# A change to a kernel

A Trainium2 kernel in raw Bass. Each change is traced through the code before it is run; then its result is given, and at the end why.

## The inputs

The reference program's inputs, by name, type and shape:

~~~text
x: float32 [2, 2048, 512]
cond_1024: float32 [2, 512]
L0_cond_Wm: float32 [512, 3072]
L0_cond_bm: float32 [3072]
L0_cond_Lam_re: float32 [128]
L0_cond_Lam_im: float32 [128]
L0_cond_B_re: float32 [128, 512]
L0_cond_B_im: float32 [128, 512]
L0_cond_C_re: float32 [512, 128]
L0_cond_C_im: float32 [512, 128]
L0_cond_D_diag: float32 [512]
L0_cond_log_step: float32 [128]
L0_cond_Wc: float32 [512, 1024]
L0_cond_bc: float32 [1024]
L0_cond_W1: float32 [512, 2048]
L0_cond_b1: float32 [2048]
L0_cond_W2: float32 [2048, 512]
L0_cond_b2: float32 [512]
L1_cond_ln_g: float32 [512]
L1_cond_ln_b: float32 [512]
L1_cond_Wg: float32 [512, 512]
L1_cond_bg: float32 [512]
L1_cond_Wb: float32 [512, 512]
L1_cond_bb: float32 [512]
L1_cond_Wqkv: float32 [1536, 512]
L1_cond_bqkv: float32 [1536]
L1_cond_Wp: float32 [512, 512]
L1_cond_bp: float32 [512]
L1_cond_W1: float32 [2048, 512]
L1_cond_b1: float32 [2048]
L1_cond_W2: float32 [512, 2048]
L1_cond_b2: float32 [512]
~~~

## The kernel

This version passes the check below. Parts that the changes do not touch are left out, as marked.

~~~python
import concourse.bass as bass
from concourse import mybir
from contextlib import ExitStack
B, L, D = 2, 2048, 512
P = 128
KT = D // P
FF = 2048
FT = FF // P
HEADS, HD = 16, 32
HG = P // HD
NG = HEADS // HG
CH = 512
NCH = L // CH
TT = CH // P
# ... lines 15 to 20 left out
AX = mybir.AxisListType
# ... lines 22 to 58 left out
def prep_stage(nc, sb, sem, psum, a, ident, columns, s5, x, wgb, vec_dram):
# ... lines 60 to 91 left out
    def rows(v, n):
        return v.rearrange("(o n d) -> o n d", o=1, n=n)
    with nc.Block() as block:
        @block.sync
        def _(sp):
            sp.dma_start(cond[:, :], a["cond_1024"]).then_inc(ld_cond, 16)
            for n, name in enumerate(("Lam_re", "Lam_im", "log_step")):
                sp.dma_start(lam[:, n:n + 1], a["L0_cond_" + name].rearrange("(p o) -> p o", o=1)).then_inc(ld_ssm, 16)
            for n, name in enumerate(("B_re", "B_im")):
                sp.dma_start(b_in[:, n, :], a["L0_cond_" + name]).then_inc(ld_ssm, 16)
            for n, name in enumerate(("C_re", "C_im")):
# ... lines 103 to 107 left out
            for b in range(B):
                for at, n, name in ((0, 6, "L0_cond_bm"), (6, 2, "L0_cond_bc"), (8, 1, "L1_cond_bg"), (9, 1, "L1_cond_bb")):
                    sp.dma_start(mod[b:b + 1, at:at + n, :], rows(a[name], n)).then_inc(ld_row, 16)
                for at, name in enumerate(("L1_cond_ln_g", "L1_cond_ln_b")):
                    sp.dma_start(ln_gb[b:b + 1, at:at + 1, :], rows(a[name], 1)).then_inc(ld_row, 16)
            sp.dma_start(wc[:, :, :], a["L0_cond_Wc"].rearrange("(k p) n -> p k n", p=P)).then_inc(ld_wc, 16)
            for n, name in enumerate(("Wg", "Wb")):
# ... lines 115 to 132 left out
        def _(pe):
# ... lines 134 to 145 left out
            for group, first in enumerate(range(0, 10, SIDE)):
# ... lines 147 to 183 left out
        def _(act):
            def copy_projections(start, stop):
                for n in range(start, stop):
# ... lines 187 to 189 left out
                    act.activation(sec[:, n % 2, :], projection(n), ACT.Copy).then_inc(sec_copied, 1)
            for n, times in enumerate((2.0, -2.0)):
                act.wait_ge(bc_tp, n + 1)
                act.activation(s5["c_hi"][:, n, :], psum[:, n, :], ACT.Copy, scale=times).then_inc(bc_hi, 1)
            act.wait_ge(cond_tp, 1)
            act.activation(cond_t[:, :, :], psum[:, 6, 0:KT * B].rearrange("p (k b) -> p k b", b=B), ACT.Copy).then_inc(cond_ready, 1)
            copy_projections(0, 4)
            for n in range(2):
                act.wait_ge(bc_tp, 3 + n)
                act.activation(s5["b_hi"][:, :, n * P:(n + 1) * P], psum[:, 2 + n, :].rearrange("p (k s) -> p k s", s=P),
                               ACT.Copy).then_inc(bc_hi, 1)
            copy_projections(4, 8)
            for j in range(2 * KT):
                act.wait_ge(gb_tp, j + 1)
                act.activation(wm[:, j % KT, j // KT * D:(j // KT + 1) * D], psum[:, j % 4, :], ACT.Copy).then_inc(gb_ready, 1)
            copy_projections(8, 10)
            act.wait_ge(col_tp, 1)
            act.activation(columns[:, :, :, :], psum[:, 6, 0:NVC * KT * B].rearrange("p (v k b) -> p v k b", k=KT, b=B),
                           ACT.Copy)
        @block.vector
        def _(dve):
# ... lines 211 to 291 left out
            for n, times in enumerate((2.0, -2.0)):
# ... lines 293 to 325 left out
def s5_stage(nc, sb, sem, psum, a, ident, columns, s5, x, w1_stage, y_first, vec_dram, y_dram):
# ... lines 327 to 349 left out
    TR, BU, CY = 0, 2, 6
# ... lines 351 to 361 left out
    with nc.Block() as block:
        @block.sync
        def _(sp):
# ... lines 365 to 372 left out
            def step(i, b, previous, following, second):
# ... lines 374 to 377 left out
                if following is None:
# ... lines 379 to 381 left out
            for b in range(B):
                sp.sem_inc(y_st[b], 16)
                sp.sem_inc(x_ld[b], 16)
# ... lines 385 to 437 left out
        def _(act):
            act.sem_inc(u_ready, U_FREE)
# ... lines 440 to 443 left out
            def split(i, b):
                c = B * i + b
                for k in range(KT):
# ... lines 447 to 452 left out
                    act.activation(u_hi[b][:, k, :], u[k % 2][:, :], ACT.Copy).then_inc(uhi_ready, 1)
            def step(i, b, previous, following, second):
                c = B * i + b
                for n in range(2):
                    act.wait_ge(state_ready, 2 * c + n + 1)
                    wait_count(act, cy_ready, TT * c)
                    act.activation(s_hi[:, n, :], state[b][:, n, :], ACT.Copy).then_inc(shi_ready, 1)
# ... lines 460 to 468 left out
        def _(dve):
            dve.sem_inc(prod_ready, PROD_FREE)
            dve.sem_inc(gated_ready, GATED_FREE)
# ... lines 472 to 498 left out
            def step(i, b, previous, following, second):
# ... lines 500 to 505 left out
                for n, (v, table) in enumerate(((re, cos), (im, sin), (im, cos), (re, sin))):
# ... lines 507 to 517 left out
                for n, (v, table) in enumerate(((0, cos), (1, sin), (1, cos), (0, sin))):
# ... lines 519 to 535 left out
        def _(pool):
            pool.sem_inc(y_ready, Y_FREE)
# ... lines 538 to 547 left out
            def step(i, b, previous, following, second):
                c = B * i + b
                for n, op in enumerate((ALU.add, ALU.subtract)):
# ... lines 551 to 556 left out
                for n, op in enumerate((ALU.subtract, ALU.add)):
# ... lines 558 to 573 left out
def ffn_stage(nc, sb, sem, psum, a, ident, columns, stage, y_first, vec_dram, y_dram, z_dram):
# ... lines 575 to 603 left out
    ACC, H, TR = 0, 4, 6
# ... lines 605 to 615 left out
    def held(w, p):
        return next((n, pieces.index((w, p))) for n, pieces in enumerate(HELD) if (w, p) in pieces)
# ... lines 618 to 626 left out
        tile, before = held(w, p)
# ... lines 628 to 644 left out
    with nc.Block() as block:
        @block.sync
        def _(sp):
            sp.sem_inc(y_ld[0], 16)
# ... lines 649 to 725 left out
        def _(act):
            act.sem_inc(u_ready, 2)
            act.sem_inc(g_ready, 2)
            act.sem_inc(glo_ready, G_FREE)
            act.sem_inc(down_ready, DOWN_FREE)
            act.sem_inc(acc_ready, ACC_FREE)
            def split_high(w, p):
                wait_loaded(act, w, p)
                act.activation(part(w1_hi, w2_hi, w, p), raw(w, p), ACT.Copy).then_inc(whi_ready, 1)
# ... lines 735 to 745 left out
            def gelu(c, j):
# ... lines 747 to 754 left out
                act.activation(h_hi[j % NH][:, :], g[j % 2], ACT.Copy).then_inc(ghi_ready, 1)
# ... lines 756 to 778 left out
        def _(dve):
            dve.sem_inc(gated_ready, TT)
            dve.sem_inc(z_ready, Z_FREE)
# ... lines 782 to 840 left out
        def _(pool):
            pool.sem_inc(ulo_ready, 2)
# ... lines 843 to 857 left out
            for n, (w, p) in enumerate(POOL[1:]):
# ... lines 859 to 867 left out
def negate_maxima(dve, tiles, turning, before, ready):
    dve.tensor_reduce(tiles["maxima"][:, 0:HG * TT], tiles["part_max"][:, :, :], AX.X, ALU.max).then_inc(turning, 1)
# ... lines 870 to 873 left out
def load_max_rows(sp, queries, neg_rows, signal):
    row = queries[3 * HD:3 * HD + 1, :, :].bitcast(F32).rearrange("o h (t r i) -> o (h t) r i", r=4, i=32)
    for r in range(4):
        sp.dma_start(row[:, :, r, :], neg_rows[32 * r:32 * r + HG * TT, :].bitcast(F32)).then_inc(signal, 16)
def qkv_stage(nc, sb, sem, psum, a, ident, columns, wq, first, z_dram, q_dram, k_dram, v_dram):
    NC = B * NCH
    SEARCH_FROM = NCH + 1
    SEARCHES = -(-HG * TT * NCH // (NC - SEARCH_FROM))
# ... lines 882 to 910 left out
    TR, QK, V = 0, 2, 5
    MX = (TR, TR + 1, 7)
    first_ld, row_ones, clear, max_ready, max_read = (sem(f"first_{n}") for n in ("ld", "ones", "clear", "max_ready", "max_read"))
# ... lines 914 to 924 left out
    def product(j):
        return j // (HG * TT), j // HG % TT, j % HG
    with nc.Block() as block:
        @block.sync
        def _(sp):
            for done, free in [(o, 32) for o in o_st] + [(v, 16) for v in v_st]:
                sp.sem_inc(done, free)
# ... lines 932 to 936 left out
            def step(c, n, nxt, search):
                if isinstance(c, int) and c == NCH:
                    for slot in range(NO):
                        sp.wait_ge(o_st[slot], 32 * ((NM // NO) * NCH + 1))
                    for row, (qp, kp) in enumerate(((0, 0), (0, 1), (1, 0))):
                        rows = slice(row * HD, (row + 1) * HD)
                        for tile, dram, part, tokens in ((first["keys"], k_dram, kp, L), (first["queries"], q_dram, qp, CH)):
                            src = dram.rearrange("e (g h d) t -> e g d h t", h=HG, d=HD)[part, 0, :, :, 0:tokens]
                            sp.dma_start(tile[rows, :, :].bitcast(F32), src).then_inc(first_ld, 16)
                if nxt is not None and not (isinstance(c, int) and c == NC - 2):
                    sp.wait_ge(norm_ready, c + 1)
                    sp.dma_start(z[n][:, :, :], chunk(z_dram, c + 2)).then_inc(z_ld[n], 16)
                for m in range(NM):
                    sp.wait_ge(olo_ready, NM * c + m + 1 + O_FREE)
                    dram = (q_dram, k_dram)[m // KT]
                    for part, tile in enumerate((o_hi[m % NO], o_lo[m % NO])):
# ... lines 953 to 966 left out
        def _(pe):
# ... lines 968 to 989 left out
            def step(c, n, nxt, search):
                todo = [] if search is None else list(range(search, min(search + SEARCHES, HG * TT * NCH)))
                if search == 0:
                    pe.wait_ge(first_ld, 16 * 6)
                def look():
                    if todo:
                        j = todo.pop(0)
                        kc, qt, h = product(j)
                        if j > 2:
                            pe.wait_ge(max_read, j - 2)
                        nc.tensor.matmul(psum[:, MX[j % 3], :], first["queries"][0:3 * HD, h, qt * P:(qt + 1) * P],
                                         first["keys"][0:3 * HD, h, kc * CH:(kc + 1) * CH], start=True, stop=True).then_inc(max_ready, 1)
# ... lines 1002 to 1012 left out
                if nxt is not None:
                    if search is not None:
                        pe.wait_ge(max_read, search + SEARCHES)
# ... lines 1016 to 1027 left out
        def _(act):
            act.sem_inc(u_ready, U_FREE)
            act.sem_inc(v_copied, V_FREE)
# ... lines 1031 to 1039 left out
            def step(c, n, nxt, search):
                for m in range(NM):
                    if m == NM // 2 and nxt is not None:
# ... lines 1043 to 1046 left out
                if nxt is not None:
                    scale(c + 1)
                for t in range(TT):
                    act.wait_ge(v_ready, TT * c + t + 1)
                    act.wait_ge(v_st[t % 2], 16 * ((TT // 2) * c + t // 2 + 1))
                    act.activation(v_out[t % 2][:, :], psum[:, V + t % 2, :], ACT.Copy).then_inc(v_copied, 1)
            for n in range(3 * KT):
# ... lines 1054 to 1057 left out
                act.activation(wt_hi[:, k, j * D:(j + 1) * D], psum[:, n % 6, :], ACT.Copy).then_inc(whi_ready, 1)
# ... lines 1059 to 1062 left out
        def _(dve):
# ... lines 1064 to 1069 left out
            for j in range(3):
                dve.tensor_copy(b_sorted[:, j * D:(j + 1) * D], b_nat[:, :].rearrange("o (c j) -> o j c", j=3)[:, j, :]).then_inc(consts, 1)
            dve.wait_ge(consts, 7)
            dve.tensor_copy(bv_parts[0:1, :], b_sorted[:, 2 * D:3 * D]).then_inc(consts, 1)
            dve.wait_ge(consts, 8)
            dve.tensor_tensor(bv_parts[32:33, :], b_sorted[:, 2 * D:3 * D], bv_parts[0:1, :].bitcast(F32), ALU.subtract).then_inc(consts, 1)
            def moments(c, n):
                dve.wait_ge(z_ld[n], 16 * (c // 2 + 1))
                ln_moments(dve, z[n], stats, mean2, var, diff, stat, MOMENT_STEPS * c)
            def normalise(c, n):
                dve.wait_ge(root_ready, c + 1)
                ln_inverse(dve, root, mean2, var, inv, off, ln_chain, INVERSE_STEPS * c)
                dve.wait_ge(ln_chain, INVERSE_STEPS * (c + 1))
                wait_count(dve, tr_ready, KT * c)
                for t in range(TT):
                    nrm = dve.tensor_scalar(norm[:, t, :], z[n][:, t, :], inv[:, t:t + 1], off[:, t:t + 1], ALU.mult, ALU.add)
                nrm.then_inc(norm_ready, 1)
            def split(c, n):
                for k in range(KT):
                    dve.wait_ge(u_ready, KT * c + k + 1 + U_FREE)
                    dve.tensor_copy(u_hi[n][:, k, :], u[k % 2][:, :]).then_inc(uhi_ready, 1)
            def step(c, n, nxt, search):
                todo = [] if search is None else list(range(search, min(search + SEARCHES, HG * TT * NCH)))
                def find(number):
                    for _ in range(min(number, len(todo))):
                        j = todo.pop(0)
                        kc, qt, h = product(j)
                        at = h * TT + qt
                        dve.wait_ge(max_ready, j + 1)
                        dve.tensor_reduce(first["part_max"][:, at, kc:kc + 1], psum[:, MX[j % 3], :], AX.X, ALU.max).then_inc(max_read, 1)
                for m in range(NM):
                    if nxt is not None and m == 2:
                        moments(c + 1, nxt)
                    if nxt is not None and m == 5:
                        normalise(c + 1, nxt)
                    find(PER_TILE)
                    dve.wait_ge(ohi_ready, NM * c + m + 1)
                    dve.scalar_tensor_tensor(out=o_lo[m % NO][:, :], in0=psum[:, QK + m % 3, :], scalar=b_col[:, m:m + 1],
                                             in1=o_hi[m % NO][:, :].bitcast(F32), op0=ALU.add, op1=ALU.subtract).then_inc(olo_ready, 1)
                if nxt is not None:
                    split(c + 1, nxt)
            dve.sem_inc(olo_ready, O_FREE)
            dve.memset(first["maxima"][:, :], 0.0).then_inc(clear, 1)
            for n in range(3 * KT):
                j, k = divmod(n, KT)
                if n == KT:
                    moments(0, 0)
                    normalise(0, 0)
                dve.wait_ge(whi_ready, n + 1)
                dve.tensor_tensor(wt_lo[:, k, j * D:(j + 1) * D], psum[:, n % 6, :], wt_hi[:, k, j * D:(j + 1) * D].bitcast(F32),
                                  ALU.subtract).then_inc(wlo_ready, 1)
            dve.wait_ge(b_tp, 1)
            dve.tensor_copy(b_col[:, :], psum[:, 7, 0:NM]).then_inc(consts, 1)
            split(0, 0)
            dve.wait_ge(consts, 10)
            steps(dve, step)
            dve.wait_ge(clear, 1)
            dve.wait_ge(max_read, HG * TT * NCH)
            negate_maxima(dve, first, turning, 0, row_ready)
        @block.gpsimd
        def _(pool):
            pool.sem_inc(ulo_ready, U_FREE)
            pool.memset(first["keys"][3 * HD:3 * HD + 1, :, :].bitcast(F32), 1.0).then_inc(row_ones, 1)
            pool.wait_ge(row_ones, 1)
            def split(c, n):
                for k in range(KT):
                    pool.wait_ge(uhi_ready, KT * c + k + 1)
                    pool.tensor_tensor(u_lo[n][:, k, :], u[k % 2][:, :], u_hi[n][:, k, :].bitcast(F32), ALU.subtract).then_inc(ulo_ready, 1)
            def step(c, n, nxt, search):
                if nxt is not None:
                    split(c + 1, nxt)
            split(0, 0)
            steps(pool, step)
def attention_stage(nc, sb, sem, psum, a, ident, wp, first, q_dram, k_dram, v_dram, att_dram):
    R = 3 * HD
    NKT = L // P
    NKC = L // CH
    BLOCKS = NG * B * NCH
    PAIRS = NKT // 2
    QUADS = PAIRS // 2
# ... lines 1150 to 1156 stand in the diff
    queries = [first["queries"]] + [sb(f"queries{n}", [P, HG, CH], F32R) for n in range(1, NQ)]
    values = [sb(f"values{b}", [P, NKT, P]) for b in range(B)]
    ones = sb("att_ones", [P, HD])
    probs = [sb(f"probs{n}", [P, HG, CH]) for n in range(NPROB)]
    pair = [sb(f"pair{n}", [P, HG, CH]) for n in range(NPAIR)]
# ... lines 1162 to 1167 stand in the diff
    q_ld, row_ld = [sem(f"q_ld{n}") for n in range(NQ)], sem("row_ld")
    att_st, consts = sem("att_st"), sem("att_consts")
    ones_ld, wp_ld = sem("ones_ld"), sem("wp_ld")
# ... lines 1171 to 1179 stand in the diff
    def group(count):
        return count // (B * NCH)
    def query_loads(count):
# ... lines 1183 to 1188 stand in the diff
        if tile % NKT == TURN_KT and 1 < tile // NKT + 1 < BLOCKS:
            return tile // NKT + 1
        return None
    with nc.Block() as block:
        @block.sync
        def _(sp):
            def load_keys(g, b, half):
                src = k_dram.rearrange("e (g h d) t -> e g d h t", h=HG, d=HD)
                at, n_tok = half * (L // 2), L // 2
                for n, part in enumerate((0, 1, 0)):
                    sp.dma_start(keys[b][n * HD:(n + 1) * HD, :, at:at + n_tok].bitcast(F32),
                                 src[part, g, :, :, b * L + at:b * L + at + n_tok]).then_inc(k_ld[b][half], 16)
            def load_values(g, b):
                sp.dma_start(values[b][:, :, :],
                             v_dram[b * L:(b + 1) * L, g * P:(g + 1) * P].rearrange("(n p) c -> p n c", p=P)).then_inc(v_ld[b], 16)
            def load_queries(count):
                src = q_dram.rearrange("e (g h d) t -> e g d h t", h=HG, d=HD)
                b, chunk = place(count)
                at = b * L + chunk * CH
                for row, part in enumerate((0, 0, 1)):
                    sp.dma_start(queries[count % NQ][row * HD:(row + 1) * HD, :, :].bitcast(F32),
                                 src[part, group(count), :, :, at:at + CH]).then_inc(q_ld[count % NQ], 16)
            def load_max_row(count):
                sp.wait_ge(neg_ready, count)
                row = queries[count % NQ][R:R + 1, :, :].bitcast(F32).rearrange("o h (t i) -> o (h t) i", i=P)
                sp.dma_start(row, rows[:, :].bitcast(F32)).then_inc(row_ld, 16)
            def store(count):
                b, chunk = place(count)
                g = group(count)
                sp.wait_ge(att_ready, count + 2)
                sp.dma_start(att_dram[g * P:(g + 1) * P, b * L + chunk * CH:b * L + (chunk + 1) * CH], att[:, :]).then_inc(att_st, 16)
            sp.sem_inc(att_st, 16)
            for half in range(2):
                sp.sem_inc(k_ld[0][half], 48)
            load_queries(1)
            load_values(0, 0)
            for b in range(1, B):
                sp.dma_start(keys[b][R:R + 1, :, :].bitcast(F32), keys[0][R:R + 1, :, :].bitcast(F32)).then_inc(ones_ld, 16)
            load_queries(2)
            for half in range(2):
                load_keys(0, 1, half)
            load_values(0, 1)
            sp.dma_start(wp[:, :, :], a["L1_cond_Wp"].rearrange("(m p) k -> p m k", p=P)).then_inc(wp_ld, 16)
            for count in range(BLOCKS):
                b, chunk = place(count)
                g = group(count)
                ends = chunk == NCH - 1 and g < NG - 1
                if ends:
                    sp.wait_ge(sc_ready, UNITS * count + UNITS // 2)
                    load_keys(g + 1, b, 0)
                if count < BLOCKS - 1:
                    load_max_row(count + 1)
                sp.wait_ge(sc_ready, UNITS * (count + 1))
                if ends:
                    load_keys(g + 1, b, 1)
                if count + NQ < BLOCKS:
                    load_queries(count + NQ)
                if ends:
                    sp.wait_ge(av_ready, NKT * (count + 1))
                    load_values(g + 1, b)
                if count > 0:
                    store(count - 1)
            store(BLOCKS - 1)
            sp.wait_ge(att_st, 16 * (BLOCKS + 1))
            sp.wait_ge(wp_ld, 16)
        @block.tensor
        def _(pe):
            items = [0]
# ... lines 1257 to 1265 stand in the diff
                b, _ = place(count)
                if j == 0:
                    pe.wait_ge(q_ld[count % NQ], query_loads(count))
                if j in (0, MAXES // 2):
                    pe.wait_ge(k_ld[b][2 * j // MAXES], 48 * (group(count) + 1))
                nc.tensor.matmul(ring_slot(), queries[count % NQ][0:R, h, qt * P:(qt + 1) * P],
                                 keys[b][0:R, h, kc * CH:(kc + 1) * CH], start=True, stop=True).then_inc(max_ready, 1)
            def turn(count):
                pe.wait_ge(max_final, count)
                nc.tensor.transpose(ring_slot()[0:HG * TT, 0:P], maxima[:, 0:HG * TT], ident[:, :]).then_inc(max_ready, 1)
            def score(count, kt, h):
                if kt == 0 and h == 0 and count > 0:
                    pe.wait_ge(row_ld, 16 * count)
                unit = UNITS * count + HG * kt + h
                if unit >= 3:
                    pe.wait_ge(exp_ready, unit - 2)
                nc.tensor.matmul(psum[:, SC + unit % 3, :], keys[place(count)[0]][0:R + 1, h, kt * P:(kt + 1) * P],
                                 queries[count % NQ][0:R + 1, h, :], start=True, stop=True).then_inc(sc_ready, 1)
            def weigh(tile):
                count, kt = tile // NKT, tile % NKT
                b, _ = place(count)
                pe.wait_ge(exp_ready, HG * (tile + 1))
                if kt == 0:
                    pe.wait_ge(o_copied, count + 1)
                    pe.wait_ge(v_ld[b], 16 * (group(count) + 1))
                for h in range(HG):
                    mm = nc.tensor.matmul(psum[h * HD:(h + 1) * HD, OUT, :], values[b][:, kt, h * HD:(h + 1) * HD],
# ... lines 1293 to 1305 stand in the diff
                found = range(searched(tile), searched(tile + 1))
                if turn_of(tile) is not None:
                    turn(turn_of(tile))
                if tile == AV_LAG:
                    pe.wait_ge(consts, 1)
                    pe.wait_ge(ones_ld, 16 * (B - 1))
                for h in range(HG):
                    score(count, kt, h)
# ... lines 1314 to 1341 stand in the diff
                    act.wait_ge(av_ready, tile - NPROB + 1)
                    act.wait_ge(pair_ready, (tile - NPROB) // 2 + 1)
                for h in range(HG):
# ... lines 1345 to 1371 stand in the diff
                        dve.wait_ge(neg_ready, count - 1)
                    dve.tensor_reduce(maxima[:, 0:HG * TT], part_max[:, :, :], AX.X, ALU.max).then_inc(max_final, 1)
# ... lines 1374 to 1386 stand in the diff
            def spread_inverse(count):
                dve.wait_ge(inverted, count + 1)
                dve.transpose(den[:, :].rearrange("p (c j) -> p c j", j=HD),
# ... lines 1390 to 1398 stand in the diff
                if count > 0 and kt == 8:
# ... lines 1400 to 1405 stand in the diff
        @block.gpsimd
        def _(pool):
            pool.sem_inc(att_ready, 1)
            def normalise(count):
# ... lines 1410 to 1416 stand in the diff
                pool.wait_ge(exp_ready, 2 * HG * (number + 1))
                if number >= NPAIR:
                    if p % 2 == 0:
                        pool.wait_ge(folded, 16 * (quad - 1))
                    else:
# ... lines 1422 to 1428 stand in the diff
                    pool.dma_start(pair[number % NPAIR][:, :, :], pair[(number - 1) % NPAIR][:, :, :],
                                   accum_op=ALU.add).then_inc(folded, 16)
            normalise(BLOCKS - 1)
def project_stage(nc, sb, sem, psum, a, ident, wp, vec_dram, att_dram, z_dram, out):
    wt_hi, wt_lo = (sb(f"wp_{n}", [P, KT, D], F32R) for n in ("hi", "lo"))
    bp_row = sb("bp_row", [1, D])
    bp_parts = sb("bp_parts", [P, D], F32R)
    bp_ones = sb("bp_ones", [P, P], F32R)
    gain = [sb(f"gain{b}", [P, D]) for b in range(B)]
    shift = [sb(f"shift{b}", [P, D]) for b in range(B)]
    att = [sb(f"p_att{b}", [P, KT, CH]) for b in range(B)]
    att_hi, att_lo = ([sb(f"p_att_{n}{b}", [P, KT, CH], F32R) for b in range(B)] for n in ("hi", "lo"))
    z = [sb(f"p_z{b}", [P, TT, D]) for b in range(B)]
    h = [sb(f"p_h{b}", [P, TT, D]) for b in range(B)]
    shifted = [sb(f"p_shifted{b}", [P, TT, D]) for b in range(B)]
    norm = [sb(f"p_norm{b}", [P, TT, D]) for b in range(B)]
    result = [sb(f"p_result{b}", [P, TT, D]) for b in range(B)]
    stats = sb("p_stats", [P, TT, 6])
    root, mean2, var, diff, inv, off = (sb(f"p_{n}", [P, TT]) for n in ("root", "mean2", "var", "diff", "inv", "off"))
    row_ld, vec_ld = sem("p_row_ld"), sem("p_vec_ld")
    att_ld, z_ld, out_st = ([sem(f"p_{n}{b}") for b in range(B)] for n in ("att_ld", "z_ld", "out_st"))
    last_st = [sem(f"p_last_st{t}") for t in range(TT)]
    consts, wt_tp, whi_ready, wlo_ready = (sem(f"p_{n}") for n in ("consts", "wt_tp", "whi", "wlo"))
    ahi_ready, alo_ready, sum_ready, h_ready = (sem(f"p_{n}") for n in ("ahi", "alo", "sum", "h"))
    stat, root_ready, ln_chain = (sem(f"p_{n}") for n in ("stat", "root", "ln_chain"))
    shifted_ready, norm_ready, scaled_ready, result_ready = (sem(f"p_{n}") for n in ("shifted", "norm", "scaled", "result"))
    H_FREE = B * TT
    def chunk(dram, i, b):
        return dram[b].rearrange("(i t p) d -> i p t d", p=P, t=TT)[bass.ds(i, 1)].rearrange("o p t d -> (o p) t d")
    def steps(engine, step):
        step(0, 0, None, (0, 1))
        with engine.Fori(0, NCH - 1) as i:
            step(i, 1, (i, 0), (i + 1, 0))
            step(i + 1, 0, (i, 1), (i + 1, 1))
        step(NCH - 1, 1, (NCH - 1, 0), None)
    with nc.Block() as block:
        @block.sync
        def _(sp):
            def load(i, b):
                sp.dma_start(att[b][:, :, :], att_dram[:, bass.ds(b * L + i * CH, CH)].rearrange("(k p) t -> p k t", p=P)).then_inc(att_ld[b], 16)
                sp.dma_start(z[b][:, :, :], chunk(z_dram, i, b)).then_inc(z_ld[b], 16)
            def store(i, b):
                sp.wait_ge(result_ready, TT * (B * i + b + 1))
                sp.dma_start(chunk(out, i, b), result[b][:, :, :]).then_inc(out_st[b], 16)
            sp.dma_start(bp_row[:, :], a["L1_cond_bp"].rearrange("(o d) -> o d", o=1)).then_inc(row_ld, 16)
            for b in range(B):
                load(0, b)
            for b in range(B):
                sp.dma_start(gain[b][:, :], vec_dram[V_GAIN_1, b:b + 1, :].broadcast_to((P, D))).then_inc(vec_ld, 16)
                sp.dma_start(shift[b][:, :], vec_dram[V_SHIFT_1, b:b + 1, :].broadcast_to((P, D))).then_inc(vec_ld, 16)
            def step(i, b, previous, loads=True):
                if loads:
                    sp.wait_ge(h_ready, TT * (B * i + b + 1) + H_FREE)
                    load(i + 1, b)
                if previous:
                    store(*previous)
            step(0, 0, None)
            with sp.Fori(0, NCH - 2) as i:
                step(i, 1, (i, 0))
                step(i + 1, 0, (i, 1))
            step(NCH - 2, 1, (NCH - 2, 0))
            step(NCH - 1, 0, (NCH - 2, 1), False)
            step(NCH - 1, 1, (NCH - 1, 0), False)
            for t in range(TT):
                sp.wait_ge(result_ready, TT * (B * NCH - 1) + t + 1)
                sp.dma_start(out[B - 1, L - (TT - t) * P:L - (TT - t - 1) * P, :], result[B - 1][:, t, :]).then_inc(last_st[t], 16)
            for b in range(B):
                sp.wait_ge(out_st[b], 16 * (NCH + 1 - b))
            for t in range(TT):
                sp.wait_ge(last_st[t], 16)
        @block.tensor
        def _(pe):
            for k in range(KT):
                for m in range(KT):
                    mm = pe.transpose(psum[:, TT + k, m * P:(m + 1) * P], wp[:, m, k * P:(k + 1) * P], ident[:, :])
                mm.then_inc(wt_tp, 1)
            pe.wait_ge(consts, 6)
            pe.wait_ge(wlo_ready, KT)
            def step(i, b, previous, following):
                c = B * i + b
# ... lines 1509 to 1518 left out
        def _(act):
            def split(i, b):
# ... lines 1521 to 1523 left out
                for k in range(KT):
                    act.activation(att_hi[b][:, k, :], att[b][:, k, :], ACT.Copy).then_inc(ahi_ready, 1)
# ... lines 1526 to 1534 left out
            for k in range(KT):
                act.wait_ge(wt_tp, k + 1)
                act.activation(wt_hi[:, k, :], psum[:, TT + k, :], ACT.Copy).then_inc(whi_ready, 1)
# ... lines 1538 to 1540 left out
        def _(dve):
            dve.sem_inc(h_ready, H_FREE)
            for b in range(B):
                dve.sem_inc(out_st[b], 16)
# ... lines 1545 to 1587 left out
        def _(pool):
            def split(i, b):
                c = B * i + b
                for k in range(KT):
                    pool.wait_ge(ahi_ready, KT * c + k + 1)
                    pool.tensor_tensor(att_lo[b][:, k, :], att[b][:, k, :], att_hi[b][:, k, :].bitcast(F32), ALU.subtract).then_inc(alo_ready, 1)
# ... lines 1594 to 1603 left out
def cond_seq_kernel(nc, a, out):
    with ExitStack() as whole:
        used = []
        def sem(name):
            used.append(nc.alloc_semaphore(name))
            return used[-1]
        def scope(stack):
            def sb(name, shape, dtype=F32):
                return stack.enter_context(nc.sbuf_tensor(name, list(shape), dtype))
            return sb
        psum = whole.enter_context(nc.psum_tensor("psum", [P, 8, CH], F32))
        sb = scope(whole)
# ... lines 1616 to 1643 left out
        with ExitStack() as block_0:
            own = scope(block_0)
            first = {"keys": own("keys0", [P, HG, L], F32R), "queries": own("queries0", [P, HG, CH], F32R),
                     "part_max": own("part_max", [P, HG * TT, NCH]), "maxima": own("maxima", [P, 32]),
# ... lines 1648 to 1672 left out
~~~

## The check

Each version is built for the chip and then run in the instruction-level simulator with its race detector on. The run must end, and the outputs must be finite and agree with the reference within bounds. A version can fail by a data race, a semaphore race, a deadlock, NaN or inf, wrong values, a read of memory that it has not written, or a refusal by the build. The simulator fills memory that was never written with NaN and refuses most reads of bytes that still belong to an earlier tile.

## Change 1, to the kernel above

~~~diff
--- before.py
+++ after.py
@@ -1150,7 +1150,8 @@
     NPROB, NPAIR, NQ = 6, 4, 3
     MAXES = HG * TT * NKC
     UNITS = HG * NKT
-    AV_LAG, SUM_LAG = 2, 9
+    AV_LAG, SUM_LAG = 3, 11
+    DIRECT = QUADS * BLOCKS - 2
     RATE, AHEAD, TURN_KT = 4, 20, 12
     FIRST_TURN = 14
     keys = [first["keys"]] + [sb(f"keys{b}", [P, HG, L], F32R) for b in range(1, B)]
@@ -1162,6 +1163,7 @@
     part_max, maxima = first["part_max"], first["maxima"]
     rows = sb("att_rows", [HG * TT, P], F32R)
     o_sum, den, att = sb("o_sum", [P, CH]), sb("den", [P, CH]), sb("att", [P, CH])
+    summed = sb("summed", [P, CH])
     inv = sb("den_inverse", [P, CH // HD])
     k_ld = [[sem(f"k_ld{b}{half}") for half in range(2)] for b in range(B)]
     v_ld = [sem(f"v_ld{b}") for b in range(B)]
@@ -1171,9 +1173,10 @@
     sc_ready, exp_ready = sem("scores_ready"), sem("exp_ready")
     av_ready, pair_ready, folded, sums_ready = sem("av_ready"), sem("pair_ready"), sem("pairs_folded"), sem("sums_ready")
     max_ready, max_read, max_final, neg_ready = (sem(n) for n in ("max_ready", "max_read", "max_final", "neg_ready"))
-    o_copied, den_copied, den_turned, att_ready = (sem(n) for n in ("o_copied", "den_copied", "den_turned", "att_ready"))
+    o_copied, den_turned, att_ready = (sem(n) for n in ("o_copied", "den_turned", "att_ready"))
     inverted, spread = sem("den_inverted"), sem("inverse_spread")
-    SC, MX, OUT, DEN = 0, 3, 6, 7
+    SC, MX, OUT = 0, 3, 7
+    NMX = 4
     def place(count):
         w = count % (B * NCH)
         return w // 2 % B, w // (2 * B) * 2 + w % 2
@@ -1183,6 +1186,8 @@
         return 48 * (count // NQ + (1 if count % NQ else 0))
     def searched(tile):
         return min((RATE + 1) * tile, RATE * tile + AHEAD, MAXES * (BLOCKS - 1))
+    def quad_of(tile):
+        return (tile - SUM_LAG) // 4 if tile >= SUM_LAG and (tile - SUM_LAG) % 4 == 0 else None
     def turn_of(tile):
         if tile == FIRST_TURN:
             return 1
@@ -1257,9 +1262,9 @@
             def ring_slot():
                 number = items[0]
                 items[0] += 1
-                if number >= 3:
-                    pe.wait_ge(max_read, number - 2)
-                return psum[:, MX + number % 3, :]
+                if number >= NMX:
+                    pe.wait_ge(max_read, number - NMX + 1)
+                return psum[:, MX + number % NMX, :]
             def search(s):
                 count, j = s // MAXES + 1, s % MAXES
                 kc, qt, h = j // (HG * TT), j // HG % TT, j % HG
@@ -1293,13 +1298,22 @@
                                           probs[tile % NPROB][:, h, :], start=(kt == 0), stop=(kt == NKT - 1))
                 mm.then_inc(av_ready, 1)
             def total(quad):
-                count, r = quad // QUADS, quad % QUADS
-                pe.wait_ge(folded, 16 * (quad + 1))
-                if r == 0:
-                    pe.wait_ge(den_copied, count + 1)
-                for h in range(HG):
-                    mm = nc.tensor.matmul(psum[h * HD:(h + 1) * HD, DEN, :], ones[:, :], pair[(2 * quad + 1) % NPAIR][:, h, :],
-                                          start=(r == 0), stop=(r == QUADS - 1))
+                direct = quad >= DIRECT
+                if not direct:
+                    pe.wait_ge(folded, 16 * (quad + 1))
+                    addends = [pair[(2 * quad + 1) % NPAIR]]
+                elif quad < QUADS * BLOCKS - 1:
+                    pe.wait_ge(pair_ready, 2 * quad + 2)
+                    addends = [pair[2 * quad % NPAIR], pair[(2 * quad + 1) % NPAIR]]
+                else:
+                    pe.wait_ge(pair_ready, 2 * quad + 1)
+                    pe.wait_ge(exp_ready, UNITS * BLOCKS)
+                    addends = [pair[2 * quad % NPAIR], probs[(4 * quad + 2) % NPROB], probs[(4 * quad + 3) % NPROB]]
+                slot = ring_slot()
+                for n, addend in enumerate(addends):
+                    for h in range(HG):
+                        mm = nc.tensor.matmul(slot[h * HD:(h + 1) * HD, :], ones[:, :], addend[:, h, :],
+                                              start=(n == 0), stop=(n == len(addends) - 1))
                 mm.then_inc(sums_ready, 1)
             for tile in range(BLOCKS * NKT):
                 count, kt = tile // NKT, tile % NKT
@@ -1314,28 +1328,24 @@
                     for s in found[h:h + 1]:
                         search(s)
                     if h == 1:
-                        if tile >= AV_LAG:
-                            weigh(tile - AV_LAG)
-                        if tile >= SUM_LAG and (tile - SUM_LAG) % 4 == 0:
-                            total((tile - SUM_LAG) // 4)
-                        for s in found[HG:]:
-                            search(s)
-            for tile in range(BLOCKS * NKT, BLOCKS * NKT + SUM_LAG):
-                if tile < BLOCKS * NKT + AV_LAG:
-                    weigh(tile - AV_LAG)
-                if (tile - SUM_LAG) % 4 == 0:
-                    total((tile - SUM_LAG) // 4)
+                        if tile % 2 == 1 and tile >= AV_LAG:
+                            weigh(tile - 3)
+                            weigh(tile - 2)
+                        if quad_of(tile) is not None:
+                            total(quad_of(tile))
+                for s in found[HG:]:
+                    search(s)
+            weigh(BLOCKS * NKT - 2)
+            total(QUADS * BLOCKS - 2)
+            weigh(BLOCKS * NKT - 1)
+            total(QUADS * BLOCKS - 1)
         @block.scalar
         def _(act):
             act.sem_inc(o_copied, 1)
-            act.sem_inc(den_copied, 1)
             def copy_out(count):
                 act.wait_ge(av_ready, NKT * (count + 1))
                 act.wait_ge(att_ready, count + 1)
                 act.activation(o_sum[:, :], psum[:, OUT, :], ACT.Copy).then_inc(o_copied, 1)
-            def copy_sums(count):
-                act.wait_ge(sums_ready, QUADS * (count + 1))
-                act.activation(den[:, :], psum[:, DEN, :], ACT.Copy).then_inc(den_copied, 1)
             for tile in range(BLOCKS * NKT):
                 count, kt = tile // NKT, tile % NKT
                 if tile >= NPROB:
@@ -1345,27 +1355,26 @@
                     unit = HG * tile + h
                     act.wait_ge(sc_ready, unit + 1)
                     act.activation(probs[tile % NPROB][:, h, :], psum[:, SC + unit % 3, :], ACT.Exp).then_inc(exp_ready, 1)
-                    if count > 0 and kt == AV_LAG - 1 and h == 2:
+                    if count > 0 and kt == 1 and h == 2:
                         copy_out(count - 1)
-                if count > 0 and kt == SUM_LAG - 4:
-                    copy_sums(count - 1)
             copy_out(BLOCKS - 1)
-            copy_sums(BLOCKS - 1)
         @block.vector
         def _(dve):
             dve.memset(ones[:, :], float(D) ** 0.5).then_inc(consts, 1)
-            items = [0]
+            items, maxed, last_sum = [0], [0], [0]
             def ring_slot():
-                number = items[0]
                 items[0] += 1
-                dve.wait_ge(max_ready, number + 1)
-                return psum[:, MX + number % 3, :]
+                return psum[:, MX + (items[0] - 1) % NMX, :]
+            def max_slot():
+                maxed[0] += 1
+                dve.wait_ge(max_ready, maxed[0])
+                return ring_slot()
             def find(s):
                 count, j = s // MAXES + 1, s % MAXES
                 kc, qt, h = j // (HG * TT), j // HG % TT, j % HG
                 if j == 0 and count > 1:
                     dve.wait_ge(max_final, count - 1)
-                dve.tensor_reduce(part_max[:, h * TT + qt, kc:kc + 1], ring_slot(), AX.X, ALU.max).then_inc(max_read, 1)
+                dve.tensor_reduce(part_max[:, h * TT + qt, kc:kc + 1], max_slot(), AX.X, ALU.max).then_inc(max_read, 1)
                 if j == MAXES - 1:
                     dve.wait_ge(max_read, items[0])
                     if count > 1:
@@ -1374,13 +1383,25 @@
             def negate(count):
                 if count > 1:
                     dve.wait_ge(row_ld, 16 * (count - 1))
-                dve.tensor_scalar(rows[:, :], ring_slot()[0:HG * TT, 0:P], -1.0, None, ALU.mult).then_inc(neg_ready, 1)
+                dve.tensor_scalar(rows[:, :], max_slot()[0:HG * TT, 0:P], -1.0, None, ALU.mult).then_inc(neg_ready, 1)
                 dve.wait_ge(neg_ready, count)
                 dve.sem_inc(max_read, 1)
+            def gather(quad):
+                count, r = quad // QUADS, quad % QUADS
+                dve.wait_ge(sums_ready, quad + 1)
+                slot = ring_slot()
+                if r == 0:
+                    if count > 0:
+                        dve.wait_ge(den_turned, count)
+                    dve.tensor_copy(summed[:, :], slot).then_inc(max_read, 1)
+                else:
+                    dve.wait_ge(max_read, last_sum[0])
+                    dve.tensor_tensor(summed[:, :], slot, summed[:, :], ALU.add).then_inc(max_read, 1)
+                last_sum[0] = items[0]
             def turn_sums(count):
-                dve.wait_ge(den_copied, count + 2)
+                dve.wait_ge(max_read, last_sum[0])
                 dve.wait_ge(att_st, 16 * (count + 1))
-                dve.transpose(att[:, :], den[:, :]).then_inc(den_turned, 1)
+                dve.transpose(att[:, :], summed[:, :]).then_inc(den_turned, 1)
             def invert(count):
                 dve.wait_ge(den_turned, count + 1)
                 dve.reciprocal(inv[:, :], att[:, :].rearrange("p (c j) -> p c j", j=HD)[:, :, 0]).then_inc(inverted, 1)
@@ -1390,9 +1411,14 @@
                               inv[:, :].unsqueeze(2).broadcast_to((P, CH // HD, HD))).then_inc(spread, 1)
             for tile in range(BLOCKS * NKT):
                 count, kt = tile // NKT, tile % NKT
+                found = range(searched(tile), searched(tile + 1))
                 if turn_of(tile) is not None:
                     negate(turn_of(tile))
-                for s in range(searched(tile), searched(tile + 1)):
+                for s in found[0:2]:
+                    find(s)
+                if quad_of(tile) is not None:
+                    gather(quad_of(tile))
+                for s in found[2:]:
                     find(s)
                 if count > 0 and kt == 7:
                     turn_sums(count - 1)
@@ -1400,6 +1426,8 @@
                     invert(count - 1)
                 if count > 0 and kt == 9:
                     spread_inverse(count - 1)
+            gather(QUADS * BLOCKS - 2)
+            gather(QUADS * BLOCKS - 1)
             turn_sums(BLOCKS - 1)
             invert(BLOCKS - 1)
             spread_inverse(BLOCKS - 1)
@@ -1410,7 +1438,7 @@
                 pool.wait_ge(spread, count + 1)
                 pool.wait_ge(o_copied, count + 2)
                 pool.tensor_tensor(att[:, :], o_sum[:, :], den[:, :], ALU.mult).then_inc(att_ready, 1)
-            for number in range(PAIRS * BLOCKS):
+            for number in range(PAIRS * BLOCKS - 1):
                 count, p, quad = number // PAIRS, number % PAIRS, number // 2
                 if p == 5 and count > 0:
                     normalise(count - 1)
@@ -1422,7 +1450,7 @@
                         pool.wait_ge(sums_ready, quad - 1)
                 pool.tensor_tensor(pair[number % NPAIR][:, :, :], probs[2 * number % NPROB][:, :, :],
                                    probs[(2 * number + 1) % NPROB][:, :, :], ALU.add).then_inc(pair_ready, 1)
-                if p % 2 == 1:
+                if p % 2 == 1 and quad < DIRECT:
                     pool.wait_ge(pair_ready, number + 1)
                     if quad > 0:
                         pool.wait_ge(folded, 16 * quad)
~~~

### Trace

1. The diff in order.
 - `AV_LAG, SUM_LAG = 3, 11`; new `DIRECT = QUADS * BLOCKS - 2`.
 - New SBUF buffer `summed` [128, 512].
 - `den_copied` goes; the ring becomes four banks (`NMX = 4`, banks 3 to 6); `OUT` moves to 7; `DEN` goes.
 - New `quad_of`.
 - PE `ring_slot` takes NMX; `total` writes a ring slot, with two direct forms for the last two quads.
 - PE loop: weighs go in pairs on odd tiles, `found[HG:]` comes after the head loop, and there is a new tail.
 - ACT: `copy_sums` goes; `copy_out` has literal `kt == 1`.
 - DVE: `max_slot`, `gather`, and `turn_sums` reading `summed`.
 - Pool: one pair fewer, and no fold for quads from DIRECT on.

2. Constants: HG = TT = NKC = 4, NKT = 16, BLOCKS = 32, MAXES = 64, UNITS = 64, PAIRS = 8, QUADS = 4, DIRECT = 126. Tiles run 0 to 511, quads 0 to 127, pairs 0 to 255.

3. Space. Visible bytes per partition: keys 65536, queries 24576, values 16384, probs 49152, pair 32768, `wp` 8192, four [P, CH] buffers 8192, small ones (rows, ones, part_max, maxima, inverse, ident) about 1600. The sum is 206400. The Trainium skill's SBUF page gives about 208 KiB usable, so about 6,400 bytes remain. Other live buffers such as `columns` are allocated in unprinted lines; nothing printed exceeds the limit.

4. Ring order: do PE and DVE number the items alike?
 PE per tile: turn, `found[0]` after score 0, `found[1]` after score 1, then `total` inside `if h == 1`, then `found[2]`, `found[3]`, `found[4:]`.
 DVE per tile: negate, `found[0:2]`, `gather`, `found[2:]`. The order is identical, also when `found` is empty.
 `quad_of` gives quad 0 at tile 11, quad 1 at 15, and quad 125 at 511 (500 / 4). Quads 126 and 127 are in both tails in the same order. Numbering agrees to the end.

5. Ring reuse. Item n waits `max_read` >= n - 3, so items 0 to n - 4 have been read. Item 4 (bank 3) waits for 1, which is item 0's read. Each item increments `max_read` once: `find` and `gather` through their instruction, `negate` by `sem_inc` after `neg_ready`. The negate increment follows earlier reads because the Trainium skill's PSUM page calls the VectorE queue strict FIFO, and its own completion is awaited. So no PE write shares a bank with a DVE read still in progress.

6. Two ready semaphores now serve one ring. `max_slot` counts `maxed` against `max_ready`, incremented only by search and turn. `gather(quad)` waits `sums_ready` >= quad + 1, incremented only by `total`. If `gather` used the `max_ready` count the counts would slip, but it calls `ring_slot` after its own wait, so they do not.

7. Is `summed` ordered? Quad 0 copies a whole [128, 512] PSUM slot into it, so every byte is written first. Later quads wait `max_read` >= `last_sum[0]`, the one-based index of the previous gather, covering the same-engine read-after-write that the Trainium skill's VectorE page says a DRAIN does not make safe. Quad 3 falls at tile 23, block 1, kt 7; `turn_sums(0)` follows in that tile with the same wait. Quad 4 at tile 27 waits `den_turned` >= 1, set by `turn_sums(0)`, before overwriting. The add has one PSUM input and one SBUF input, which is legal. At the end, quads 126 and 127 have r = 2 and 3, then `turn_sums(31)`.

8. `den` loses its first writer. `spread_inverse` writes `den[:, :]` through the full `(c j)` view, shape (128, 16, 32), so `normalise` reads written bytes. Overwrite: `spread_inverse(c)` follows `turn_sums(c)`, which waits `att_st` >= 16*(c + 1): initial 16 plus c stores. Store c - 1 follows `normalise(c-1)`, the last reader of `den`. Closed.

9. Weighs. Tile 3 does 0 and 1; tile 17 does 14 and 15; tile 511 does 508 and 509; the tail does 510 and 511. Nothing is skipped. Can ACT and PE stick? Exp of tile t waits weigh(t - 6), issued at tile t - 3 (t even) or t - 4 (t odd), where PE needs exps only through tile t - 5 or t - 6 for it. That holds.
 At tile 17, ACT's `copy_out(0)` after head 2 waits `av_ready` 16; weigh(15) was issued before score head 2. weigh(16), at tile 19, waits `o_copied` 2. No cycle.

10. Does the later sum block the pool? Pair 2q + 1 waits `sums_ready` >= q - 1, so total(q - 2), at tile 4q + 3. ACT first needs that pair at tile 4q + 8. total(q - 2) needs fold q - 2, started after pair 2q - 3. ACT at tile 4q + 3 needs only pair 2q - 2, which waits for fold q - 2. No cycle.
 `normalise(c-1)` at pair 8c + 5 waits for DVE tile 16c + 9; ACT needs that pair only at 16c + 16. SP's store(c - 2), needed by `turn_sums(c-1)` at tile 16c + 7, waits for scores of block c - 1 and at most weigh(16c - 1), issued at tile 16c + 1.

11. The direct tail.
 - Quad 126 reads pairs 252 and 253 (slots 0 and 1) after `pair_ready` 254.
 - Quad 127 reads pair 254 (slot 2) after `pair_ready` 255, plus probs of tiles 510 and 511 after `exp_ready` 2048. The pool makes pairs 0 to 254, so 255 is reached.
 - Pair 254 waits `folded` 16*126; folds 0 to 125 supply exactly that. Pair 253 waits `sums_ready` 125, total(124) at tile 507.
 - ACT's largest `pair_ready` demand is 505 // 2 + 1 = 253, so omitting pair 255 starves nobody, and no later exp overwrites tiles 510 and 511.

12. Accumulation. `total` loops addends outside and heads inside. Each head owns one 32-partition quadrant of the bank, `start` on n = 0 and `stop` on the last. The Trainium skill's PSUM page says groups in different quadrants of one bank are independent, so one head's clear does not reach another's partial sum. Ordinary quads have one addend with both flags.

13. Remaining reads. `ones` and `ones_ld` are awaited at tile 3, before the first `total` at 11 and the first score on `keys[1]` at tile 32. Turn 1 at tile 14: `searched(13)` = 65, so item 63 was issued in tile 12 and `max_final` can arrive. Moving `found[HG:]` keeps it before the next tile's turn on both engines.

14. Weighing. No printed line leaves a read unordered, a slot miscounted or a wait short of increments. The riskiest new access is the in-place add into `summed` from a ring shared with the maxima; `dve.wait_ge(max_read, last_sum[0])` closes the add and the matching DVE order of step 4 closes the slot. What remains is unprinted allocation against the space left. The forecast is a pass.

Verdict before the run: it passes the check (chance of passing: 88 in 100).

### Result

The version passed the check. It also gave the right result on a Trainium2 chip.

## Why change 1 passed

A near version deadlocked:

~~~text
DeadlockException: Deadlock detected!
simulate(): machine quiescent with 42 timeline(s) still parked — deadlock:
  core 0 I-21284: parked on SemWait { wait: SyncWait { sync_type: semaphore, id: 150, ant_name: Some("scores_ready"), wait_mode: sem_ge_imm, wait_value: Some(55), wait_reg: None }, receive_overhead_ns: 8 }
  core 0 I-26493: parked on SemWait { wait: SyncWait { sync_type: semaphore, id: 158, ant_name: Some("max_final"), wait_mode: sem_ge_imm, wait_value: Some(1), wait_reg: None }, receive_overhead_ns: 11 }
[cut]
~~~

From that version to this one:

~~~diff
--- before.py
+++ after.py
@@ -1334,6 +1334,6 @@
                         if quad_of(tile) is not None:
                             total(quad_of(tile))
-                        for s in found[HG:]:
-                            search(s)
+                for s in found[HG:]:
+                    search(s)
             weigh(BLOCKS * NKT - 2)
             total(QUADS * BLOCKS - 2)
@@ -1419,7 +1419,5 @@
                 if quad_of(tile) is not None:
                     gather(quad_of(tile))
-                for s in found[HG:]:
-                    find(s)
-                for s in found[2:HG]:
+                for s in found[2:]:
                     find(s)
                 if count > 0 and kt == 7:
~~~

The easiest break is the order of searches inside a tile, since `find` of a block's first maximum waits for the previous block's result: `if j == 0 and count > 1: dve.wait_ge(max_final, count - 1)`. Tile 12 has searches 60 to 64. Search 63 has j = 63 and issues the reduction that increments `max_final`. Search 64 has j = 0, count 2, and waits `max_final` >= 1. The passing DVE runs `found[0:2]`, then `for s in found[2:]:`, so 63 precedes 64.

The near version put `found[HG:]`, search 64, before `found[2:HG]`, searches 62 and 63. PE matched it, so ring numbering still agreed; DVE waited for an increment behind it in its own queue. The message fits: `max_final` wait value 1. `max_read` then stops at 63 (searches 0 to 61 and one gather), so PE can issue ring items through 66, search 65. It blocks on search 66, before tile 13's head 2. Only 54 scores are out, and ACT's next exp waits `scores_ready` 55. The message names no engine; PE never reaches `turn(1)` at tile 14, so the `max_final` wait is very likely DVE's. The rule comes from the code: a wait must not precede, on its own queue, the only instruction that satisfies it.

The trace in hindsight. The forecast was right. Step 4 decided most: its ascending order is the property that matters, but it tested only whether PE and DVE agree, which the near version also satisfied. Step 13 touched `max_final` for `turn` alone; no step tested `find`'s wait at j = 0.
Step 9: "PE needs exps only through tile t - 5 or t - 6" is false. Score head 1 before the weigh waits 4T - 1 exps, reaching tile t - 4 or t - 5; still no cycle.
Step 10: "pair 2q - 2, which waits for fold q - 2" is false. It waits `folded` 16*(q - 2), folds through q - 3.
The pass settles the allocation left open in steps 3 and 14.

To carry over. When searches are reordered around a shared ring, check not only that producer and consumer use the same order, but also that no item's wait, here on `max_final` at j = 0, comes before the item on the same queue that increments it.
